# Graph attention, linear attention mixing and routed feed-forward with layer normalisation

A Trainium2 kernel in raw Bass, and a series of changes to it. Each change is traced through the code, then its result is given.

A first pass over 49 node tiles turns each normalised tile on TensorE, writes node rows to `h_tab` and `xx_d`, and builds the edge step tables `srcT`, `dstT` and `dst_d`. Edge batches then run through a ring of three buffers: GpSimd gathers source rows, ScalarE squares and exponentiates, VectorE builds one-hots and scales messages, and TensorE sums each step into a bank of `MB`. VectorE adds each step's sum into the node tile's slice of `acc`, with `summed` and `added` passing the banks back and forth. The query, key and mixing work is interleaved in the same batches, and a routed feed-forward with layer normalisation follows. Ordering between engines is by explicit semaphores, and the early step tables, the ring buffers and the later weights share the columns of `work`.

## The inputs

The reference program's inputs, by name, type and shape:

~~~text
x: float32 [6250, 256]
src: int32 [206250]
dst: int32 [206250]
L0_gnn_W: float32 [256, 256]
L0_gnn_attn_l: float32 [1, 8, 32]
L0_gnn_attn_r: float32 [1, 8, 32]
L0_gnn_bias: float32 [256]
L0_mix_W_qkv: float32 [256, 768]
L0_mix_b_qkv: float32 [768]
L0_mix_W_out: float32 [256, 256]
L0_mix_b_out: float32 [256]
L0_ffn_Wr: float32 [256, 8]
L0_ffn_br: float32 [8]
L0_ffn_W1: float32 [8, 256, 512]
L0_ffn_b1: float32 [8, 512]
L0_ffn_W2: float32 [8, 512, 256]
L0_ffn_b2: float32 [8, 256]
L0_ffn_gamma: float32 [256]
L0_ffn_beta: float32 [256]
~~~

## The kernel

This version passes the check below. Parts that the changes do not touch are left out, as marked.

~~~python
import math
from contextlib import ExitStack
import concourse.bass as bass
from concourse import mybir
F32 = mybir.dt.float32
BF16 = mybir.dt.bfloat16
I32 = mybir.dt.int32
ALU = mybir.AluOpType
ACT = mybir.ActivationFunctionType
AX = mybir.AxisListType
RMAX = bass.bass_isa.ReduceOp.max
P = 128
N = 6250
C = 256
H = 8
HC = C // H
KC = C // P
NT = -(-N // P)
LAST = N - (NT - 1) * P
E = 206250
G = 2
EG = G * P
U = -(-E // EG)
STEPS = U + NT - 1
SB = 4
LAG = 2
HS = SB // 2
MB = [3, 4]
TB = SB * G
NB = -(-STEPS // SB)
A1 = 8
R3 = 3
IT = NB // R3
KCH = -(-(NB * SB + SB) // P)
KS = KCH * P
UCH = -(-U // P)
UF = U // P
ROW = 448
ROWS = [4, 5, 6, 7][-(KS // ROW):]
NONE = 16384
TW = C + H
PARTS = 3
AW = 2 * H
NE = 8
F = 512
FC = F // P
TOP = 2
CAPACITY = float(math.ceil(N * 1.25 / NE))
SLOPE = 0.2
LN_EPS = 1e-5
EPS_DIV = 1e-7
EPS_NORM = 1e-12
TINY = 1e-30
SPREAD = 40.0
BIG = 1e30
XP = 7
NXP = NT // XP
XH = 4 * XP
XD = NT - 10
FG = 3
HB = [2, 3, 7, 2, 3, 7, 2, 3]
HB_BEFORE = [-1, 0, -2] + [f - 2 for f in range(3, len(HB))]
NG = NT // FG
A2_LAST = NT - 1
KV = A2_LAST + 1
B_FIRST = KV + 1
B_LAST = B_FIRST + (NT - 1) // R3
assert NB == IT * R3 + 1 and NT == FG * NG + 1 and (NT - 1) % R3 == 0 and (NT - 1) % A1 == 0 and B_LAST < IT
assert (R3 * SB) % len(MB) == 0 and KS % ROW == 0
def wait(eng, sem, count):
    if isinstance(count, int) and count <= 0:
        return
    eng.wait_ge(sem, count)
class Chain:
    def __init__(self, eng, sem, base=0):
        self.eng, self.sem, self.n = eng, sem, base
    def __call__(self, ins):
        ins.then_inc(self.sem, 1)
        self.n = self.n + 1
        self.eng.wait_ge(self.sem, self.n)
def build(nc, x, src, dst, W, attn_l, attn_r, gnn_bias, W_qkv, b_qkv, W_out, b_out,
          Wr, br, W1, b1, W2, b2, gamma, beta, out):
    h_tab = nc.dram_tensor("h_tab", [NT * P, TW], F32).ap()
    xx_d = nc.dram_tensor("xx_d", [NT, P, 2 * C], F32).ap()
    xn_d, xnt_d = xx_d[:, :, 0:C], xx_d[:, :, C:2 * C]
    dst_d = nc.dram_tensor("dst_d", [KS, EG], BF16).ap()
    q2t_d = nc.dram_tensor("q2t_d", [NT, P, C], F32).ap()
    with ExitStack() as ctx:
        def sb(name, shape, dt=F32):
            return ctx.enter_context(nc.sbuf_tensor(name, shape, dt))
        def sem(name):
            return ctx.enter_context(nc.semaphore(name))
        def sems(name, n):
            return [sem(f"{name}{i}") for i in range(n)]
        bank = [ctx.enter_context(nc.psum_tensor(f"bank{i}", [P, 512], F32)) for i in range(8)]
        X = sb("X", [P, NT, C])
        acc = sb("acc", [P, NT * TW])
        WORK = R3 * TB * (TW + P + P // 2)
# ... lines 99 to 108 left out
        zb = sb("zb", [P, R3, 3, TB * H])
        zs = sb("zs", [P, TB, AW])
        pcol = sb("pcol", [P, 1])
        ident = sb("ident", [P, P])
# ... lines 113 to 150 left out
        RW = TB * TW
# ... lines 152 to 167 left out
        def view(n):
            nonlocal o
            o += n
            return work[:, o - n:o]
        prod = view(KC * C).rearrange("p (k n) -> p k n", k=KC)
        attn = view(2 * C).rearrange("p (a n) -> p a n", a=2)
        kio = view(KS)
        past = view(KS)
        iotai = past.bitcast(I32)
        kcol = view(KCH)
        ucol = view(KCH)
        tcol = view(KCH)
        first = view(1)
        lastd = view(UCH).bitcast(I32)
        lastf = view(UCH)
        tlow = view(NT)
        below = view(UCH * NT).rearrange("p (c t) -> p c t", t=NT)
        ucol_i = view(KCH).bitcast(I32)
        f_src = view(KCH * EG).rearrange("p (c e) -> p c e", e=EG)
        f_dst = view(KCH * EG).rearrange("p (c e) -> p c e", e=EG)
        g_src, g_dst = (f.bitcast(I32) for f in (f_src, f_dst))
        b_dst = view(KCH * EG // 2).bitcast(BF16).rearrange("p (c e) -> p c e", e=EG)
        assert o <= WORK, (o, WORK)
        A_COLS = A1 * (2 * C + C + 2 * H)
        o = 0
        def early(n):
            nonlocal o
            o += n
            return acc[:, o - n:o]
        xx_a = [early(2 * C) for _ in range(A1)]
        xn_a = [a[:, 0:C] for a in xx_a]
        xnt_a = [a[:, C:2 * C].rearrange("p (k n) -> p k n", k=KC) for a in xx_a]
        h_a = [early(C + 2 * H) for _ in range(A1)]
        assert o == A_COLS
        o = 0
        w1_sb = view(TOP * KC * F).rearrange("p (e k f) -> p e k f", e=TOP, k=KC)
        w2_sb = view(TOP * FC * C).rearrange("p (e f d) -> p e f d", e=TOP, f=FC)
        b1_sb = view(TOP * FC).rearrange("p (e f) -> p e f", e=TOP)
        x2s = [view(FG * C).rearrange("p (t c) -> p t c", t=FG) for _ in range(2)]
        x2t = [view(KC * FG * P).rearrange("p (k n) -> p k n", k=KC) for _ in range(2)]
        hT = [a.rearrange("p (f n) -> p f n", f=TOP * FC)
              for a in (view(TOP * FC * FG * P), cols[:, 0:TOP * FC * FG * P])]
        y = [wqkv[:].rearrange("p k n -> p (k n)")[:, i * FG * C:(i + 1) * FG * C].rearrange("p (t c) -> p t c", t=FG)
             for i in range(2)]
        gb = view(2 * C).rearrange("p (a c) -> p a c", a=2)
        ystat = view(2 * FG * 6).rearrange("p (a t s) -> p a t s", a=2, s=6)
        ysc = view(2 * 6 * FG).rearrange("p (a s t) -> p a s t", a=2, s=6)
        assert o <= WORK, (o, WORK)
        def acc_tile(t):
            return acc[:, t * TW:(t + 1) * TW]
        var_ready = sem("var_ready")
        root_ready = sem("root_ready")
        x_measured = sem("x_measured")
        x_loaded = sems("x_loaded", 8)
        wg_loaded = sem("wg_loaded")
        w_loaded = sem("w_loaded")
        id_set = sem("id_set")
        iota_set = sem("iota_set")
        acc_zero = sem("acc_zero")
        dve_own = sem("dve_own")
        lastd_loaded = sem("lastd_loaded")
        lastd_clear = sem("lastd_clear")
        below_ready = sem("below_ready")
        tiles_counted = sem("tiles_counted")
        past_ready = sem("past_ready")
        steps_counted = sem("steps_counted")
        t_ready = sem("t_ready")
        ucol_ready = sem("ucol_ready")
        steps_gathered = sem("steps_gathered")
        f_ready = sem("f_ready")
        steps_turned = sem("steps_turned")
        steps_kept = sem("steps_kept")
        wg_ready = sem("wg_ready")
        pool_own = sem("pool_own")
        w_summed = sem("w_summed")
        wqk_ready = sem("wqk_ready")
        wvt_turned = sem("wvt_turned")
        wvt_kept = sem("wvt_kept")
        wvo_made = sem("wvo_made")
        wvo_kept = sem("wvo_kept")
        bvx_ready = sem("bvx_ready")
        crow_ready = sem("crow_ready")
        xn_ready = sem("xn_ready")
        xn_turned = sem("xn_turned")
        xnt_kept = sem("xnt_kept")
        h_made = sem("h_made")
        h_kept = sem("h_kept")
        a_kept = sem("a_kept")
        xx_stored = sems("xx_stored", A1)
        h_stored = sems("h_stored", A1)
        ext_ready = sem("ext_ready")
        ext_all = sem("ext_all")
        flag_ready = sem("flag_ready")
# ... lines 261 to 264 left out
        seg_hot = sem("seg_hot")
        seg_spread = sem("seg_spread")
        seg_own = sem("seg_own")
        idx_ready = sem("idx_ready")
        step_begun = sem("step_begun")
        gathered = sems("gathered", R3)
        hot_ready = sem("hot_ready")
        dst_kept = sem("dst_kept")
        dst_stored = sem("dst_stored")
        dst_in = sems("dst_in", R3)
        hotT_ready = sem("hotT_ready")
        dst_squared = sem("dst_squared")
        a2c_picked = sem("a2c_picked")
        z_own = sem("z_own")
        u_ready = sem("u_ready")
        ex_ready = sem("ex_ready")
        den_ready = sem("den_ready")
        msg_ready = sem("msg_ready")
        summed = sem("summed")
        added = sem("added")
        load_begun = sem("load_begun")
        xnt_loaded = sem("xnt_loaded")
        xn_loaded = sem("xn_loaded")
        qk_made = sem("qk_made")
        roots = sem("roots")
        q2_squared = sem("q2_squared")
        q_own = sem("q_own")
        k2_ready = sem("k2_ready")
        k2_squared = sem("k2_squared")
        kx_added = sem("kx_added")
        q2_turned = sem("q2_turned")
        q2t_kept = sem("q2t_kept")
        q2t_stored = sem("q2t_stored")
        kx_kept = sem("kx_kept")
        kx_turned = sem("kx_turned")
        kxt_kept = sem("kxt_kept")
        kvw_made = sem("kvw_made")
        kvw_ready = sem("kvw_ready")
        mix_loaded = sems("mix_loaded", R3)
        mix_made = sem("mix_made")
        mix_added = sem("mix_added")
        msg_scaled = sem("msg_scaled")
        x1_made = sem("x1_made")
        x2_late = sem("x2_late")
        x2_scaled = sem("x2_scaled")
        x2_ready = sem("x2_ready")
        mean_made = sem("mean_made")
        mean_kept = sem("mean_kept")
        logits_made = sem("logits_made")
        soft_in = sem("soft_in")
        soft_out = sem("soft_out")
        route_ready = sem("route_ready")
        w1_loaded = sem("w1_loaded")
        e_loaded = sem("e_loaded")
        wsel_made = sem("wsel_made")
        w2_scaled = sem("w2_scaled")
        b2_ready = sem("b2_ready")
        b2_made = sem("b2_made")
        x2_staged = sem("x2_staged")
        x2_turned = sem("x2_turned")
        x2t_kept = sem("x2t_kept")
        hid_made = sem("hid_made")
        hid_kept = sem("hid_kept")
        y_made = sem("y_made")
        y_added = sem("y_added")
        y_own = sem("y_own")
        y_ready = sem("y_ready")
        out_stored = sems("out_stored", 2)
        block = ctx.enter_context(nc.Block())
        xv = x[0:(NT - 1) * P, :].rearrange("(t p) c -> p t c", p=P)
        XC = (NT - 1) // 6
        NX1, NX = 2 * TOP, 2 * TOP + 2
        NWG, NW = 3, 9
        LN = [(g * A1, g * A1 + A1) for g in range(NT // A1)] + [(NT - 1, NT)]
        LN_AT = [g * A1 + 5 for g in range(NT // A1)]
        TT = 3
        T_CONVERT = 30
        T_TURN = T_CONVERT + 3
        def phases(eng, batch):
            def three(i, side, first=False):
                for q in range(R3):
                    batch(i, q, side, first)
            three(0, "qk")
            with eng.Fori(1, A2_LAST) as i:
                three(i, "qk")
            three(A2_LAST, "qk")
            three(KV, "kv")
            three(B_FIRST, "mix", True)
            with eng.Fori(B_FIRST + 1, B_LAST) as i:
                three(i, "mix")
            three(B_LAST, "mix_end")
            with eng.Fori(B_LAST + 1, IT) as i:
                three(i, "")
            batch(IT, 0, "", False)
        def first_pass(tile):
            for t in range(NT):
                tile(t, t % A1, t // A1)
        def table_chunks(t):
            n = t - T_TURN
            return range(KCH * n // TT, KCH * (n + 1) // TT) if 0 <= n < TT else ()
        def all_stored(eng, sems_):
            for p in range(A1):
                eng.wait_ge(sems_[p], 16 * ((NT - 1 - p) // A1 + 1))
        @block.sync
        def _(sp):
            HX = XC // 2
            sp.dma_start(X[:, 0:HX, :], xv[:, 0:HX, :]).then_inc(x_loaded[0], 16)
            sp.dma_start(X[:, HX:XC, :], xv[:, HX:XC, :]).then_inc(x_loaded[7], 16)
            sp.wait_ge(lastd_clear, 1)
            sp.dma_start(lastd[:, 0:UF], dst[0:UF * P, EG - 1:EG].rearrange("(c p) o -> p (c o)", p=P),
                         allow_slow_non_contiguous=True).then_inc(lastd_loaded, 16)
            sp.dma_start(lastd[0:U - UF * P, UF:UCH], dst[UF * P:U, EG - 1:EG],
                         allow_slow_non_contiguous=True).then_inc(lastd_loaded, 16)
            for c in range(1, 6):
                sp.dma_start(X[:, c * XC:(c + 1) * XC, :], xv[:, c * XC:(c + 1) * XC, :]).then_inc(x_loaded[c], 16)
            sp.wait_ge(dve_own, 1)
            sp.dma_start(X[0:LAST, NT - 1, :], x[(NT - 1) * P:N, :]).then_inc(x_loaded[6], 16)
            def tile(t, p, n):
                sp.wait_ge(xnt_kept, t + 1)
                sp.dma_start(xx_d[t:t + 1].rearrange("o p c -> p (o c)"), xx_a[p]).then_inc(xx_stored[p], 16)
                sp.wait_ge(h_kept, t + 1)
                sp.dma_start(h_tab[t * P:(t + 1) * P, :], h_a[p][:, 0:TW]).then_inc(h_stored[p], 16)
                if t == T_CONVERT + 2:
                    sp.wait_ge(dst_kept, 1)
                    sp.dma_start(dst_d.rearrange("(c p) e -> p c e", p=P), b_dst).then_inc(dst_stored, 16)
            first_pass(tile)
            all_stored(sp, xx_stored)
            def load_dst(b, q):
                sp.dma_start(hotT[q].rearrange("p j e -> p (j e)"),
                             dst_d[bass.ds(b * SB, SB)].rearrange("s e -> (s e)").unsqueeze(0).to_broadcast([P, SB * EG])
                             ).then_inc(dst_in[q], 16)
            sp.wait_ge(dst_stored, 16)
            sp.wait_ge(wvo_made, 1)
            load_dst(0, 0)
# ... lines 399 to 401 left out
            def store_q2t(t):
                sp.wait_ge(q2t_kept, t + 1)
                sp.dma_start(q2t_d[bass.ds(t, 1)].rearrange("o p c -> p (o c)"),
                             q2t_c[:].rearrange("p k n -> p (k n)")).then_inc(q2t_stored, 16)
# ... lines 406 to 444 left out
            def store(g, p):
                sp.wait_ge(y_ready, g + 1)
                if isinstance(g, int) and g == NG:
                    sp.dma_start(out[g * FG * P:N, :], y[p][0:LAST, 0, :]).then_inc(out_stored[p], 16)
                    return
                sp.dma_start(out[bass.ds(g * FG * P, FG * P), :].rearrange("(t p) c -> p t c", p=P),
                             y[p][:, :, :]).then_inc(out_stored[p], 16)
# ... lines 452 to 458 left out
        def _(pool):
# ... lines 460 to 488 left out
            all_stored(pool, h_stored)
            pool.wait_ge(dst_stored, 16)
            def batch(i, q, side, first):
                b = i * R3 + q
                pool.wait_ge(idx_ready, b + 1)
                for j in range(TB):
                    if j % G == 0:
                        wait(pool, summed, SB * (b - R3) + j // G + 1)
                        pool.sem_inc(step_begun, 1)
                    nc.gpsimd.indirect_dma_start(
# ... lines 499 to 505 left out
            def seg_gathers():
                with pool.Fori(0, NB * TB) as j:
                    pool.wait_ge(seg_hot, j + 1)
                    nc.gpsimd.tensor_copy(seg_i[:], srcT[:, bass.ds(j, 1)]).then_inc(seg_idx, 1)
                    pool.wait_ge(seg_idx, j + 1)
                    pool.sem_inc(seg_begun, 1)
                    nc.gpsimd.indirect_dma_start(
                        out=seg_rows, out_offset=None, in_=h_tab,
                        in_offset=bass.IndirectOffsetOnAxis(ap=seg_i[:, 0:1], axis=0)).then_inc(seg_in, 16)
                pool.wait_ge(seg_hot, NB * TB + 1)
            phases(pool, batch)
            def stage(g, p, n):
                wait(pool, x2_turned, g - 1)
                a3 = acc[:].rearrange("p (t w) -> p t w", w=TW)
                nc.gpsimd.tensor_copy(x2s[p][:, 0:n, :], a3[:, bass.ds(g * FG, n), 0:C]).then_inc(x2_staged, 1)
# ... lines 521 to 529 left out
        def _(act):
# ... lines 531 to 545 left out
            def root(n, r):
                act.wait_ge(var_ready, n + 1)
                nc.scalar.activation(r, r, ACT.Sqrt).then_inc(root_ready, 1)
            act.wait_ge(lastd_clear, 1)
            nc.scalar.copy(acc[:, A_COLS:], small[:, 31:32].to_broadcast([P, NT * TW - A_COLS])).then_inc(acc_zero, 1)
            def turned_xn(t, p, n):
                act.wait_ge(xn_turned, t + 1)
                wait(act, h_made, t - A1 + 1)
                wait(act, xx_stored[p], n * 16)
                nc.scalar.copy(xnt_a[p].rearrange("p k n -> p (k n)"), bank[p % 2][:, 0:C]).then_inc(xnt_kept, 1)
            def tile(t, p, n):
                if t + 1 < NT:
                    turned_xn(t + 1, (p + 1) % A1, n + (p + 1) // A1)
                act.wait_ge(h_made, t + 1)
                wait(act, h_stored[p], n * 16)
                wait(act, a_kept, t - A1 + 1)
                nc.scalar.copy(h_a[p], bank[2 + p % 2][:, 0:C + 2 * H]).then_inc(h_kept, 1)
                if t in LN_AT:
                    g = LN_AT.index(t) + 1
                    root(g, rstd[:, LN[g][0]:LN[g][1]])
                for c in table_chunks(t):
                    act.wait_ge(steps_turned, c + 1)
                    pt = bank[6 + c % 2][:, 0:2 * G * P].rearrange("p (a g k) -> p a k g", a=2, g=G)
                    nc.scalar.copy(srcT[:, c * P * G:(c + 1) * P * G].rearrange("p (k g) -> p k g", g=G),
                                   pt[:, 0]).then_inc(steps_kept, 1)
                    nc.scalar.copy(dstT[:, c * P * G:(c + 1) * P * G].rearrange("p (k g) -> p k g", g=G),
                                   pt[:, 1]).then_inc(steps_kept, 1)
            root(0, rstd[:, 0:A1])
            turned_xn(0, 0, 0)
            first_pass(tile)
            act.wait_ge(steps_kept, 2 * KCH)
            def index(b, q):
                nc.scalar.copy(idx[:, q, :], srcT[:, bass.ds(b * TB, TB)]).then_inc(idx_ready, 1)
            def transposed(b, q, n):
                act.wait_ge(dst_in[q], n * 16)
                nc.scalar.activation(hotT[q], hotT[q], ACT.Square, bias=pcol[:]).then_inc(dst_squared, 1)
                act.wait_ge(dst_squared, b + 1)
                nc.scalar.activation(hotT[q], hotT[q], ACT.Relu, bias=ones[:, 0:1], scale=-1.0).then_inc(hotT_ready, 1)
            def weights(b, q):
                act.wait_ge(u_ready, b + 1)
                u = zb[:, q, 0, :].rearrange("p (j h) -> p j h", h=H)
                nc.scalar.activation(pk_ex, u, ACT.Exp).then_inc(ex_ready, 1)
                nc.scalar.activation(ring[q][:, :, C:TW], u, ACT.Exp).then_inc(den_ready, 1)
            for q in range(R3):
                index(q, q)
            act.wait_ge(wvt_turned, 1)
            act.wait_ge(dst_stored, 16)
            nc.scalar.copy(wvT.rearrange("p k n -> p (k n)"), bank[5][:]).then_inc(wvt_kept, 1)
            for stored in (h_stored, xx_stored):
                all_stored(act, stored)
            act.wait_ge(a_kept, NT)
            act.wait_ge(acc_zero, 1)
            nc.scalar.copy(acc[:, 0:A_COLS], acc[:, A_COLS:2 * A_COLS]).then_inc(acc_zero, 1)
            transposed(0, 0, 1)
            transposed(1, 1, 1)
            weights(0, 0)
            def batch(i, q, side, first):
                b = i * R3 + q
                last = isinstance(i, int) and i == IT
                if not last:
                    act.wait_ge(gathered[q], 16 * TB * (i + 1))
                    index(b + R3, q)
                    weights(b + 1, (q + 1) % R3)
                    transposed(b + 2, (q + 2) % R3, i + 1 if q < 1 else i + 2)
                if side == "qk":
                    if q == 1:
                        act.wait_ge(qk_made, i + 1)
                        wait(act, q2_turned, i)
                        nc.scalar.activation(q2[:], bank[5][:, 0:C], ACT.Square, accum_out=qs[:, 0:1]).then_inc(q2_squared, 1)
                        nc.scalar.activation(k2[:], bank[5][:, C:2 * C], ACT.Square, accum_out=qs[:, 1:2]).then_inc(q2_squared, 1)
                    if q == 2:
                        act.wait_ge(k2_ready, i + 1)
                        nc.scalar.activation(sq[:], q2[:], ACT.Square, accum_out=nq[:, bass.ds(i, 1)]).then_inc(k2_squared, 1)
                        act.wait_ge(k2_squared, i * 2 + 1)
                        nc.scalar.activation(sq[:], k2[:], ACT.Square).then_inc(k2_squared, 1)
                if (side == "qk" and q == 0 and not (isinstance(i, int) and i == 0)):
                    keep_q2t(i - 1)
                if side == "kv" and q == 0:
                    keep_q2t(NT - 1)
                    act.wait_ge(k2_squared, 2 * NT)
                    nc.scalar.activation(nq[:], nq[:], ACT.Sqrt).then_inc(roots, 1)
                    act.wait_ge(kx_kept, 1)
                    nc.scalar.activation(small[:, 16:16 + KC], kx[:, :, C + 1], ACT.Sqrt).then_inc(roots, 1)
                if side == "kv" and q == 1:
                    act.wait_ge(kx_turned, 1)
                    nc.scalar.copy(wqkv[:].rearrange("p k n -> p (k n)")[:, 0:2 * C], bank[5][:]).then_inc(kxt_kept, 1)
            def keep_q2t(t):
                act.wait_ge(q2_turned, t + 1)
                wait(act, q2t_stored, 16 * t)
                nc.scalar.copy(q2t_c[:].rearrange("p k n -> p (k n)"), bank[5][:, 0:C]).then_inc(q2t_kept, 1)
            phases(act, batch)
# ... lines 637 to 652 left out
            def x2_out(g, p, n):
                act.wait_ge(x2_turned, g + 1)
                for k in range(KC):
                    nc.scalar.copy(x2t[p][:, k, 0:n * P], bank[k][:, 0:n * P]).then_inc(x2t_kept, 1)
            def hidden(g, p, n, roots=True):
                for f in range(TOP * FC):
                    if f == FC and roots:
                        root(g + len(LN), ysc[:, p, 5, :])
                    act.wait_ge(hid_made, g * (TOP * FC) + f + 1)
                    nc.scalar.activation(hT[p][:, f, 0:n * P], bank[HB[f]][:, 0:n * P], ACT.Gelu,
                                         bias=b1_sb[:, f // FC, f % FC:f % FC + 1]).then_inc(hid_kept, 1)
# ... lines 664 to 677 left out
        def _(pe):
# ... lines 679 to 682 left out
            def xn_in(t, p):
                pe.wait_ge(xn_ready, t + 1)
                wait(pe, xnt_kept, t - 1)
                for k in range(KC):
                    ins = turn(bank[p % 2][:, k * P:(k + 1) * P], xn_a[p][:, k * P:(k + 1) * P], ident[:])
                ins.then_inc(xn_turned, 1)
# ... lines 689 to 736 left out
            def pick(b, q):
                _, ts = nc.values_load_multi_w_load_instructions(
                    t_a2c[0:1, bass.ds(b * SB, SB)], engines=[mybir.EngineType.PE], min_val=0,
                    max_val=(NT - 1) * PARTS * AW, skip_runtime_bounds_check_because="steps' node tiles are clamped")
                pe.wait_ge(hotT_ready, b + 1)
                wait(pe, u_ready, b)
                for j in range(TB):
                    ins = mm(bank[2][:, j * PARTS * AW:(j + 1) * PARTS * AW], hotT[q][:, j, :],
                             a2p[:, bass.ds(ts[j // G], PARTS * AW)], start=True, stop=True)
                ins.then_inc(a2c_picked, 1)
# ... lines 747 to 763 left out
            def batch(i, q, side, first):
                b = i * R3 + q
                last = isinstance(i, int) and i == IT
                if not last:
                    pick(b + 1, (q + 1) % R3)
                for s in range(SB):
                    if s % HS == 0:
                        pe.wait_ge(msg_ready, b * 2 + s // HS + 1)
                    if s == 0:
                        pe.wait_ge(den_ready, b + 1)
                    wait(pe, added, b * SB + s + 1 - len(MB))
                    for g in range(G):
                        ins = mm(bank[MB[(q * SB + s) % len(MB)]][:, 0:TW], hot[q][:, s * G + g, :], ring[q][:, s * G + g, :],
                                 start=(g == 0), stop=(g == G - 1))
                    ins.then_inc(summed, 1)
# ... lines 779 to 831 left out
            def x2_in(g, p, n):
                pe.wait_ge(x2_staged, g + 1)
                wait(pe, x2t_kept, g * KC)
                for k in range(KC):
                    for j in range(n):
                        ins = turn(bank[k][:, j * P:(j + 1) * P], x2s[p][:, j, k * P:(k + 1) * P], ident[:])
                ins.then_inc(x2_turned, 1)
# ... lines 839 to 862 left out
            def hidden(g, p, n):
                pe.wait_ge(x2t_kept, (g + 1) * KC)
                for f in range(TOP * FC):
                    before = HB_BEFORE[f]
                    wait(pe, hid_kept, g * (TOP * FC) + before)
                    for k in range(KC):
                        ins = mm(bank[HB[f]][:, 0:n * P], w1_sb[:, f // FC, k, (f % FC) * P:(f % FC + 1) * P],
                                 x2t[p][:, k, 0:n * P], start=(k == 0), stop=(k == KC - 1))
                    ins.then_inc(hid_made, 1)
            def down(g, p, n):
                pe.wait_ge(hid_kept, (g + 1) * (TOP * FC))
                for j in range(n):
                    wait(pe, y_added, g * FG + j - FG + 1)
                    for f in range(TOP * FC):
                        ins = mm(bank[4 + j][:, 0:C], hT[p][:, f, j * P:(j + 1) * P], w2_sb[:, f // FC, f % FC, :],
                                 start=(f == 0), stop=(f == TOP * FC - 1))
                    ins.then_inc(y_made, 1)
# ... lines 880 to 901 left out
        def _(dve):
            v = nc.vector
            own = Chain(dve, dve_own)
            def ln_var(link, st, s, m, r):
                v.tensor_tensor(s[1], st[:, :, 2], st[:, :, 5], ALU.add).then_inc(link.sem, 1)
                v.tensor_tensor(s[2], st[:, :, 1], st[:, :, 4], ALU.add).then_inc(link.sem, 1)
                link.n = link.n + 2
                link(v.tensor_tensor(s[0], st[:, :, 1], st[:, :, 4], ALU.subtract))
                link(v.scalar_tensor_tensor(out=s[0], in0=s[0], scalar=C / 4.0, in1=s[0], op0=ALU.mult, op1=ALU.mult))
                v.tensor_scalar(m, s[2], 0.5, None, ALU.mult).then_inc(link.sem, 1)
                link.n = link.n + 1
                link(v.tensor_tensor(s[1], s[1], s[0], ALU.add))
                v.tensor_scalar(r, s[1], 1.0 / C, LN_EPS, ALU.mult, ALU.add).then_inc(var_ready, 1)
            def ln_root(link, n, r):
                dve.wait_ge(root_ready, n + 1)
                link(v.reciprocal(r, r))
            def ln_stats(link, n, st, s, m, r):
                ln_var(link, st, s, m, r)
                ln_root(link, n, r)
# ... lines 921 to 935 left out
            def measure(t):
                v.bn_stats(stat[:, t, :], X[:, t, :]).then_inc(x_measured, 1)
            def ln_of(g):
                a, e = LN[g]
                return stat[:, a:e, :], [sc[:, n, a:e] for n in range(4)], mean[:, a:e], rstd[:, a:e]
# ... lines 941 to 966 left out
            def pasts():
                dve.wait_ge(tiles_counted, 1)
                own(v.tensor_tensor(first[0:NT], bank[7][0:NT, 480:481], ucol[0:NT, 0:1], ALU.add))
                v.tensor_scalar(past[0:NT, :], kio[0:NT, :], first[0:NT], None, ALU.is_ge).then_inc(past_ready, 1)
# ... lines 971 to 983 left out
            def tile(t, p, n):
# ... lines 985 to 1008 left out
                if t == A1 + 1:
                    dve.wait_ge(w_loaded, 16 * NW)
                    own(v.tensor_copy(bvx, bv_col[:].unsqueeze(2).to_broadcast([P, KC, P])))
                    dve.sem_inc(bvx_ready, 1)
                if t == T_CONVERT:
                    convert()
                if t >= 3:
                    keep(t - 3, (p - 3) % A1)
            def keep(t, p):
                dve.wait_ge(h_kept, t + 1)
                v.tensor_copy(a2c[:, t * AW:(t + 1) * AW], h_a[p][:, C:C + AW]).then_inc(a_kept, 1)
            def convert():
                dve.wait_ge(steps_gathered, 16 * 2 * KCH)
                v.tensor_copy(f_src.rearrange("p c e -> p (c e)"), g_src.rearrange("p c e -> p (c e)")).then_inc(f_ready, 1)
                for c in range(KCH):
                    ins = v.tensor_scalar(f_dst[:, c, :], g_dst[:, c, :], tcol[:, c:c + 1], None, ALU.subtract)
                ins.then_inc(f_ready, 1)
                dve.wait_ge(f_ready, 2)
                v.tensor_copy(b_dst.rearrange("p c e -> p (c e)"), f_dst.rearrange("p c e -> p (c e)")).then_inc(dst_kept, 1)
# ... lines 1028 to 1037 left out
            def one_hots(b, q):
                wait(dve, summed, (b - R3 + 1) * SB)
                v.tensor_tensor(hot[q], iota_b.unsqueeze(1).to_broadcast([P, TB, P]),
                                dstT[:, bass.ds(b * TB, TB)].unsqueeze(2).to_broadcast([P, TB, P]),
                                ALU.is_equal).then_inc(hot_ready, 1)
            own(v.tensor_copy(iota_b, iota_p[:]))
            dve.wait_ge(steps_kept, 2 * KCH)
            dve.wait_ge(dst_stored, 16)
            one_hots(0, 0)
            one_hots(1, 1)
# ... lines 1048 to 1064 left out
            with dve.If(wide > 0):
# ... lines 1066 to 1072 left out
                dve.sem_inc(seg_hot, 1)
                with dve.Fori(0, NB * SB) as k:
                    t = dve.value_load(t_acc[0:1, bass.ds(k, 1)], min_val=0, max_val=(NT - 1) * TW)
                    for g in range(G):
# ... lines 1077 to 1095 left out
            own(v.tensor_tensor(cz, a2v[:, :, H:AW], cz, ALU.add))
            own(v.scalar_tensor_tensor(out=a2v[:, :, 0:H], in0=cz, scalar=SLOPE, in1=cz, op0=ALU.mult, op1=ALU.max))
            for k in range(PARTS):
                part = a2p[:].rearrange("p (t k a) -> p t k a", k=PARTS, a=AW)[:, :, k, :]
                own(v.tensor_copy(part, a2v))
                if k < PARTS - 1:
                    own(v.tensor_tensor(a2v, a2v, part, ALU.subtract))
            dve.sem_inc(c_ready, 1)
            for stored in (h_stored, xx_stored):
                all_stored(dve, stored)
            dve.wait_ge(acc_zero, 2)
            def exponents(b, q, n):
                dve.wait_ge(gathered[q], n * 16 * TB)
                dve.wait_ge(a2c_picked, b + 1)
                z = [zb[:, q, k, :].rearrange("p (j h) -> p j h", h=H) for k in range(3)]
                pk = bank[2][:, 0:TB * PARTS * AW].rearrange("p (j k a) -> p j a k", k=PARTS, a=AW)
                link = Chain(dve, z_own, b * 4)
                link(v.tensor_reduce(zs[:], pk, AX.X, ALU.add))
                link(v.tensor_tensor(z[0], ring[q][:, :, C:TW], zs[:, :, H:AW], ALU.add))
                link(v.scalar_tensor_tensor(out=z[1], in0=z[0], scalar=SLOPE, in1=z[0], op0=ALU.mult, op1=ALU.max))
                link(v.tensor_tensor(z[2], z[1], zs[:, :, 0:H], ALU.subtract))
                v.tensor_scalar(z[0], z[2], 0.0, None, ALU.min).then_inc(u_ready, 1)
            exponents(0, 0, 1)
            def batch(i, q, side, first):
                b = i * R3 + q
                last = isinstance(i, int) and i == IT
                begin = isinstance(i, int) and i == 0 and q == 0
                before = 0 if begin else LAG
                _, ts = nc.values_load_multi_w_load_instructions(
                    t_acc[0:1, bass.ds(b * SB - before, before + SB - LAG)], engines=[mybir.EngineType.DVE], min_val=0,
                    max_val=(NT - 1) * TW, skip_runtime_bounds_check_because="steps' node tiles are clamped")
                def scale(k):
                    m = ring[q][:, k * 4:k * 4 + 4, 0:C].rearrange("p j (h c) -> p j h c", h=H)
                    ex = pk_ex[:, k * 4:k * 4 + 4, :].unsqueeze(3).to_broadcast([P, 4, H, HC])
                    v.tensor_tensor(m, m, ex, ALU.mult).then_inc(msg_ready, 1)
                def add(s):
                    n = b * SB + s
                    dve.wait_ge(summed, n + 1)
                    wait(dve, added, n)
                    a = acc[:, bass.ds(ts[s + before], TW)]
                    v.tensor_tensor(a, bank[MB[(q * SB + s) % len(MB)]][:, 0:TW], a, ALU.add).then_inc(added, 1)
                dve.wait_ge(ex_ready, b + 1)
                scale(0)
                if not begin:
                    add(-2)
                scale(1)
                if not begin:
                    add(-1)
                if not last:
                    one_hots(b + 2, (q + 2) % R3)
                if side == "mix" and first and q == 0:
                    dve.wait_ge(kvw_made, 1)
                    for k in range(KC):
                        own(v.scalar_tensor_tensor(out=kvw[:, k, :], in0=bvo[:], scalar=kx[:, k, C:C + 1],
                                                   in1=bank[6 + k][:, 0:C], op0=ALU.mult, op1=ALU.add))
                        own(v.tensor_scalar(kvw[:, k, :], kvw[:, k, :], small[:, 20 + k:21 + k], 1.0 / math.sqrt(N),
                                            ALU.mult, ALU.mult))
                    dve.sem_inc(kvw_ready, 1)
                if side == "mix" or (side == "mix_end" and q < 2):
                    t = (i - B_FIRST) * R3 + q - 1
                    if not (first and q == 0):
                        dve.wait_ge(mix_made, t + 1)
                        xt = X[:, bass.ds(t, 1), :]
                        v.tensor_tensor(xt, xt, bank[5][:, 0:C].unsqueeze(1), ALU.add).then_inc(mix_added, 1)
                        dve.wait_ge(mix_added, t * 2 + 1)
                        v.scalar_tensor_tensor(out=xt, in0=bank[6][:, 0:C].unsqueeze(1), scalar=nq[:, bass.ds(t, 1)],
                                               in1=xt, op0=ALU.mult, op1=ALU.add).then_inc(mix_added, 1)
                add(0)
                if not last:
                    exponents(b + 1, (q + 1) % R3, i + 1 if q < 2 else i + 2)
                add(1)
                if side == "qk" and q == 2:
                    dve.wait_ge(q2_squared, (i + 1) * 2)
                    lq = Chain(dve, q_own, i * 2)
                    lq(v.tensor_scalar(qs[:, 2:4], qs[:, 0:2], EPS_DIV, None, ALU.add))
                    lq(v.reciprocal(qs[:, 4:6], qs[:, 2:4]))
                    v.tensor_scalar(q2[:], q2[:], qs[:, 4:5], None, ALU.mult)
                    v.tensor_scalar(k2[:], k2[:], qs[:, 5:6], None, ALU.mult).then_inc(k2_ready, 1)
                if side == "kv" and q == 0:
                    dve.wait_ge(kx_added, NT)
                    for k in range(KC):
                        own(v.tensor_copy(kx[:, k, :], bank[6 + k][:, 0:C + 2]))
                    dve.sem_inc(kx_kept, 1)
                if side == "kv" and q == 1:
                    kn = small[:, 16:16 + KC]
                    dve.wait_ge(roots, 2)
                    own(v.tensor_scalar(kn, kn, EPS_NORM, None, ALU.max))
                    own(v.reciprocal(small[:, 20:20 + KC], kn))
                    own(v.tensor_scalar(nq[:], nq[:], EPS_NORM, None, ALU.max))
                    own(v.reciprocal(nq[:], nq[:]))
            phases(dve, batch)
            for n in range(NB * SB - LAG, NB * SB):
                dve.wait_ge(summed, n + 1)
                dve.wait_ge(added, n)
                t = dve.value_load(t_acc[0:1, n:n + 1], min_val=0, max_val=(NT - 1) * TW)
                a = acc[:, bass.ds(t, TW)]
                v.tensor_tensor(a, bank[MB[n % len(MB)]][:, 0:TW], a, ALU.add).then_inc(added, 1)
            a3 = acc[:].rearrange("p (t w) -> p t w", w=TW)
            dve.wait_ge(added, NB * SB)
            den = a3[:, :, C:TW]
            own(v.tensor_scalar(a1t[:], den, TINY, None, ALU.max))
            own(v.reciprocal(a1t[:], a1t[:]))
            dve.wait_ge(mix_added, 2 * NT)
            for c in range(NXP + 2):
                if c < NXP:
                    m = a3[:, c * XP:(c + 1) * XP, 0:C].rearrange("p t (h c) -> p t h c", h=H)
                    r_ = a1t[:, c * XP:(c + 1) * XP, :].unsqueeze(3).to_broadcast([P, XP, H, HC])
                    v.tensor_tensor(m, m, r_, ALU.mult).then_inc(msg_scaled, 1)
                if 0 < c <= NXP:
                    dve.wait_ge(msg_scaled, c)
                    xc = X[:, (c - 1) * XP:c * XP, :]
                    v.tensor_tensor(xc, xc, a3[:, (c - 1) * XP:c * XP, 0:C], ALU.add).then_inc(x1_made, 1)
                if c > 1:
                    dve.wait_ge(x1_made, c - 1)
                    for t in range((c - 2) * XP, (c - 1) * XP):
# ... lines 1211 to 1221 left out
            def r(n, w=NE):
                return route[0:1, n, 0:w]
# ... lines 1224 to 1283 left out
                def wide(a):
                    return a.unsqueeze(1).to_broadcast([P, n, C])
# ... lines 1286 to 1304 left out
_IN = ['x', 'src', 'dst', 'L0_gnn_W', 'L0_gnn_attn_l', 'L0_gnn_attn_r', 'L0_gnn_bias', 'L0_mix_W_qkv', 'L0_mix_b_qkv',
       'L0_mix_W_out', 'L0_mix_b_out', 'L0_ffn_Wr', 'L0_ffn_br', 'L0_ffn_W1', 'L0_ffn_b1', 'L0_ffn_W2', 'L0_ffn_b2',
       'L0_ffn_gamma', 'L0_ffn_beta']
def kernel(**inputs):
# ... lines 1309 to 1313 left out
    for name in _IN:
# ... lines 1315 to 1320 left out
        args.append(nc.dram_tensor(name, a.shape, mybir.dt.from_np(a.dtype), kind="ExternalInput").ap())
    args.append(nc.dram_tensor("out", (N, C), F32, kind="ExternalOutput").ap())
# ... lines 1323 to 1326 left out
~~~

## The check

Each version is built for the chip and then run in the instruction-level simulator with its race detector on. The run must end, and the outputs must be finite and agree with the reference within bounds. A version can fail by a data race (a PSUM bank conflict among them), a semaphore race, a deadlock, NaN or inf, wrong values, a read of memory that it has not written, or a refusal by the build. The simulator fills memory that was never written with NaN and refuses most reads of bytes that still belong to an earlier tile.

## Change 1, to the kernel above

~~~diff
--- before.py
+++ after.py
@@ -338,7 +338,7 @@
         LN = [(g * A1, g * A1 + A1) for g in range(NT // A1)] + [(NT - 1, NT)]
         LN_AT = [g * A1 + 5 for g in range(NT // A1)]
         TT = 3
-        T_CONVERT = 30
+        T_CONVERT = 43
         T_TURN = T_CONVERT + 3
         def phases(eng, batch):
             def three(i, side, first=False):
~~~

The change moves `T_CONVERT` from 30 to 43, and with it `T_TURN` and the tiles at which `convert`, the store to `dst_d` and `table_chunks` act. Two things are to be checked: whether `table_chunks` yields all `KCH` chunks before the first pass ends at `NT`, and whether `b_dst` and the tables it is made from keep their bytes until their last readers finish.

`first_pass` runs `t` from 0 to 48. With `T_CONVERT` at 43, VectorE calls `convert` in tile 43, SP issues the `dst_d` store in tile 45, and `T_TURN` is 46. `table_chunks` returns chunks 0 to 1 at tile 46, 2 to 3 at 47 and 4 to 6 at 48. That is all 7 of `KCH`, and the last one falls in the last tile, so `steps_kept` receives its 14 increments.

`b_dst` is read by SP's store, which adds 16 to `dst_stored`. SP before `load_dst(0, 0)`, ScalarE before the `wvT` copy, GpSimd before its batches and VectorE before `one_hots(0, 0)` each wait for 16. `f_src` and `f_dst` are turned by TensorE, and ScalarE waits for `steps_turned` at `c + 1` before each chunk's two copies. ScalarE and VectorE then wait for `steps_kept` at `2 * KCH`, and the gathers of GpSimd's batches wait for `idx_ready`, which `index` raises only past that wait. These orders are counts and name no tile, so a later tile leaves every one in force.

Verdict: it passes the check.

Result: the version passed the check.

## Change 2, on top of change 1

~~~diff
--- before.py
+++ after.py
@@ -1137,6 +1137,7 @@
                 dve.wait_ge(ex_ready, b + 1)
                 scale(0)
                 if not begin:
+                    add(-3)
                     add(-2)
                 scale(1)
                 if not begin:
~~~

The change adds a call `add(-3)` before `add(-2)` in every VectorE batch but the first, with `LAG` still 2. Two things are to be checked: whether `ts[s + before]` gives the node tile of step `b * SB - 3` in that call, and whether each step's sum enters `acc` exactly once, so that `added` equals the number of steps taken from the banks of `MB`.

With `LAG` at 2 and `SB` at 4, every batch but the first loads four values of `t_acc`, starting at `b * SB - 2`. In `add(-3)` the index `s + before` is -1, which Python reads as the last of the four. That is the tile of step `b * SB + 1`, so the first place does not hold.

Batch 0 runs `add(0)` and `add(1)`, so steps 0 and 1 are taken and `added` is 2. In batch 1, `add(-3)` has `n` = 1. It waits for `summed` at 2 and `added` at 1, both already met, and reads `MB[(4 - 3) % 2]`, which is bank 4.

TensorE refills bank 4 with step 3, which needs `added` at 3 + 1 - 2 = 2 and `msg_ready` at 2, both supplied by batch 0. `summed` at 2 covers steps 0 and 1 only, so nothing orders VectorE's read against step 3's matmuls. The Trainium skill's PSUM page says the hardware does not arbitrate such accesses. If bank 4 then still holds step 1, that step also enters `acc` twice, and `added` counts the extra call, so the second place does not hold either.

Verdict: it fails with a data race.

Result: the version failed with a data race.

~~~text
PsumBankConflict: PSUM bank conflict (core 0): DVE READ(bank4) and the earlier PE WRITE(bank4) both use PSUM bank 4, partitions 0-31, and nothing orders them: the earlier instruction is PE instruction #274 and engine DVE is only synchronized with PE instructions through #270. Two engines may not access one 2048-byte PSUM bank within the same 32-partition quadrant at the same time, reads included and whether or not their bytes overlap (here partitions 0-127 on PE and 0-127 on DVE): the bank is one single-ported RAM per partition and the hardware does not arbitrate. On trn2 the NEFF runs to completion and NRT reports TRAINIUM_NC_ERROR_TYPE_PSUM_COLLISION (NRT_EXEC_COMPLETED_WITH_ERR, code 1004), a colliding read can return corrupted data and a colliding Activation or DVE write is mostly dropped; measured for every pairing of a PE write, an Activation read or write and a DVE read or write in one block, clean across quadrants and across banks. Order the two with a semaphore wait, or put them on different banks. (neuron-cc's scheduler fences such pairs, in a pass concourse does not run; Tile serializes the accesses to each PSUM bank.)
[cut]
~~~

## Change 3, on top of change 1

~~~diff
--- before.py
+++ after.py
@@ -18,14 +18,14 @@
 NT = -(-N // P)
 LAST = N - (NT - 1) * P
 E = 206250
-G = 2
+G = 1
 EG = G * P
 U = -(-E // EG)
 STEPS = U + NT - 1
-SB = 4
-LAG = 2
+SB = 8
+LAG = 3
 HS = SB // 2
-MB = [3, 4]
+MB = [3, 4, 0]
 TB = SB * G
 NB = -(-STEPS // SB)
 A1 = 8
@@ -1137,10 +1137,12 @@
                 dve.wait_ge(ex_ready, b + 1)
                 scale(0)
                 if not begin:
+                    add(-3)
                     add(-2)
                 scale(1)
                 if not begin:
                     add(-1)
+                add(0)
                 if not last:
                     one_hots(b + 2, (q + 2) % R3)
                 if side == "mix" and first and q == 0:
~~~

The change sets `G` to 1, `SB` to 8 and `LAG` to 3, adds bank 0 to `MB`, and inserts `add(-3)` and an earlier `add(0)` in the VectorE batch. Two things are to be checked: whether the `add` calls across consecutive batches cover each step exactly once, and whether the `added` counts that TensorE awaits are reached only after the bank to be refilled has been read.

A batch now calls `add` for -3, -2, -1, 0, then the older `add(0)` and `add(1)`. Batch 0 skips the negative three and takes steps 0, 0 and 1; batch 1 begins at step 8 - 3 = 5. Steps 2, 3 and 4 are never taken and step 0 is taken twice, so coverage fails.

TensorE's step `n` awaits `added` at `n - 2`. The first `add(0)` raises `added` to 1, which admits step 3 into bank 3 while the second `add(0)` has still to read that bank, so the second place fails too.

The break needs no TensorE timing. In both calls `n` is the integer 0, so `wait(dve, added, n)` returns at once. Between them stands `one_hots(2, 2)`, whose count is also 0. The second call waits only for `summed` at 1, already met, then reads the `acc` slice at `ts[0]` that the first writes. The Trainium skill's VectorE page says the drain does not make a same-engine read after write safe. It measured one intervening instruction as enough, and `one_hots` is one, but the race detector looks for an order and no semaphore wait here gives one. Batch 1's wait for `added` at 5, with only 3 given, comes later in the program.

Verdict: it fails with a data race.

Result: the version failed with a data race.

~~~text
RaceCondition: Single-core race (core 0)
READ(acc) without proper synchronization with prior op WRITE(acc) which is DVE instruction #283, but this READ is only synchronized with DVE instructions through #281.
Prior Instruction I-7259 : DVE TensorTensor out=[dt.float32@acc_set:R[DVE_tmp_7262][[12936, 128], [1, 264]]] in=[dt.float32@bank3_set:[[512, 128], [1, 264]], dt.float32@acc_set:R[DVE_tmp_7262][[12936, 128], [1, 264]]] op=AluOpType.add  update:S[added]++1
Current Instruction I-7266 : DVE TensorTensor wait:S[summed]>=1 out=[dt.float32@acc_set:R[DVE_tmp_7262][[12936, 128], [1, 264]]] in=[dt.float32@bank3_set:[[512, 128], [1, 264]], dt.float32@acc_set:R[DVE_tmp_7262][[12936, 128], [1, 264]]] op=AluOpType.add  update:S[added]++1
~~~
